# A change to a kernel

A Trainium2 kernel in raw Bass. Each change is traced through the code before it is run; then its result is given, and at the end why.

## The inputs

From the reference program:

~~~python
kernel_name = 'mk_cond_seq_d4_seqx_r8_4514a8'
~~~

The reference program's inputs, by name, type and shape:

~~~text
x: float32 [32, 128, 144]
cond_1152: float32 [32, 144]
L0_cond_w_mod: float32 [144, 864]
L0_cond_b_mod: float32 [864]
L0_cond_w_qkv: float32 [144, 432]
L0_cond_b_qkv: float32 [432]
L0_cond_g_q: float32 [9]
L0_cond_g_k: float32 [9]
L0_cond_w_proj: float32 [144, 144]
L0_cond_b_proj: float32 [144]
L0_cond_w1: float32 [144, 576]
L0_cond_b1: float32 [576]
L0_cond_w2: float32 [576, 144]
L0_cond_b2: float32 [144]
L1_cond_P: float32 [144, 64]
L1_cond_W: float32 [2016, 144]
L1_cond_b: float32 [2016]
L2_cond_W_qkv: float32 [144, 432]
L2_cond_b_qkv: float32 [432]
L2_cond_W_proj: float32 [144, 144]
L2_cond_b_proj: float32 [144]
L2_cond_W_fc1: float32 [144, 576]
L2_cond_b_fc1: float32 [576]
L2_cond_W_fc2: float32 [576, 144]
L2_cond_b_fc2: float32 [144]
L2_cond_W_ada: float32 [144, 864]
L2_cond_b_ada: float32 [864]
L3_cond_w_adaln: float32 [144, 864]
L3_cond_b_adaln: float32 [864]
L3_cond_w_qkv: float32 [144, 432]
L3_cond_b_qkv: float32 [432]
L3_cond_w_proj: float32 [144, 144]
L3_cond_b_proj: float32 [144]
L3_cond_w_gate: float32 [144, 4]
L3_cond_w1: float32 [4, 144, 576]
L3_cond_b1: float32 [4, 576]
L3_cond_w2: float32 [4, 576, 144]
L3_cond_b2: float32 [4, 144]
~~~

## The kernel

This version passes the check below. Parts that the changes do not touch are left out, as marked.

~~~python
import numpy as np
from contextlib import ExitStack
import concourse.bass as bass
from concourse import mybir
F32 = mybir.dt.float32
F32R = mybir.dt.float32r
BF = mybir.dt.bfloat16
ALU = mybir.AluOpType
ACT = mybir.ActivationFunctionType
AX = mybir.AxisListType
B, T, C, NH, HD, FF, D = 32, 128, 144, 16, 9, 576, 64
G = 4
NG = B // G
NPAIR = B // 2
S_SQ = 12
SCALE = HD ** -0.5
EPS = 1e-6
SGC = 144
LAY = (0, 2, 3)
NE = {0: 1, 2: 1, 3: 4}
FCOLS = {l: NE[l] * FF + 64 for l in LAY}
NA = len(LAY) * B
NM = len(LAY) * NG
ROTS = {6: (0, 1), 7: (2, 3, 4, 5, 6, 7)}
X_PART = (0, 1, 2, 2, 3, 3, 3, 3)
PC = C + 4
SH_A, SC_A, G_A, SH_M, SC_M, G_M = range(6)
NQA, NVA, NT = 3, 4, 3
PIECES = []
# ... lines 30 to 32 left out
def last_piece(l, part):
    return max(j for j, p in enumerate(PIECES) if p[0] == l and p[1] == part)
def experts():
    return [(m, x) for m in range(NM) for x in range(NE[LAY[m // NG]])]
EXPERTS = experts()
HIDX = {mx: k for k, mx in enumerate(EXPERTS)}
FREED = {"xt": "xe", "qt": "qe", "kt": "ke", "mt": "me", "pv": "oe", "ga": "gc", "ot": "on", "nt": "ne", "pj": "py", "mxt": "mxe",
         "up": "ue", "gm": "gmc", "dn": "de", "rxt": "rxe", "ru": "rz", "rr": "rw", "rv": "re", "qb": "qc", "s1": "mx", "s2": "ex"}
IN_PLACE = ("mod", "rt", "qu", "e1", "e3", "e5", "e6", "e7", "sq")
BANKS = {"B": 4, "S": 2}
def freed_by(stage, i):
    if stage == "qkv":
        return "v" if i[0] < B else "r1", i
    return FREED[stage], i
def bank_kind(stage):
    if stage in ("s1", "s2"):
        return "S"
    return "B" if stage in FREED or stage == "qkv" or stage in IN_PLACE else None
def fit(steps):
    done, free, held, late = [], dict(BANKS), {}, []
    def place(step):
        stage, i = step
        kind = bank_kind(stage)
        if kind and not free[kind] or step in held and held[step] is None:
            return False
        done.append(step)
        if step in held:
            free[held.pop(step)] += 1
        if kind and stage not in IN_PLACE:
            free[kind] -= 1
            held[freed_by(stage, i)] = kind
        return True
    for step in steps:
        if bank_kind(step[0]) and step[0] not in IN_PLACE:
# ... lines 67 to 78 left out
PAIR = {"ln": (-2.1, -2.1, -2.1), "xh": (-1.85, -1.85, -1.85), "xt0": (-1.6, -1.6, -1.6), "xe0": (-1.5, -1.5, -1.5),
        "xt1": (-1.52, -1.52, -1.52), "xe1": (-1.42, -1.42, -1.42), "xs": (-1.3, -1.3, -1.3)}
TILE = {"qkv": (-0.95, -0.95, -0.95), "v": (-0.85, -0.85, -0.85), "n1": (-0.8, 0, 0), "n2": (-0.05, 0, 0),
        "h1": (0.05, -0.7, -0.7), "r1": (0.12, -0.63, -0.63), "h2": (0.19, -0.56, -0.56), "r2": (0.26, -0.49, -0.49),
        "qt": (0.36, 0.36, 0.36), "qe": (0.42, 0.42, 0.42), "kt": (0.44, 0.44, 0.44), "ke": (0.5, 0.5, 0.5),
        "s10": (0.62, 0.62, 0.62), "mx0": (0.68, 0.68, 0.68), "s11": (0.72, 0.72, 0.72), "mx1": (0.82, 0.82, 0.82),
        "mq": (0.95, 0.95, 0.95), "mt": (1.08, 1.08, 1.08), "me": (1.15, 1.15, 1.15), "s20": (1.25, 1.25, 1.25),
        "ex0": (1.31, 1.31, 1.31), "s21": (1.35, 1.35, 1.35), "ex1": (1.43, 1.43, 1.43), "pv": (1.56, 1.56, 1.56),
        "oe": (1.66, 1.66, 1.66), "ga": (1.5, 1.5, 1.5), "gc": (1.57, 1.57, 1.57), "ot": (1.8, 1.8, 1.8), "on": (1.86, 1.86, 1.86),
        "nt": (1.96, 1.96, 1.96), "ne": (2.02, 2.02, 2.02), "pj": (2.14, 2.14, 2.14), "py": (2.22, 2.22, 2.22)}
GROUP = {"mln": (0, 0, 0), "mxh": (0.25, 0.25, 0.25), "mxt": (0.4, 0.4, 0.4), "mxe": (0.48, 0.48, 0.48), "mxs": (1.0, 1.0, 1.0),
         "rt": (1.02, 1.02, 1.02)}
EXPERT = {"up": (1.2, 1.2, 1.2), "ue": (1.3, 1.3, 1.3), "ge": (2.15, 2.15, 2.15), "gm": (2.3, 2.3, 2.3), "gmc": (2.35, 2.35, 2.35),
          "dn": (2.38, 2.38, 2.38), "de": (2.6, 2.6, 2.6)}
STEP = {"mxt": (0.12, 0.12, 0.12), "up": (0.18, 0.18, 0.18), "dn": (0.45, 0.45, 0.45), "expert": (1.0, 1.0, 1.0)}
START = {"layer 2": 4.5, "layer 3": 4.5, "mlp": (2.6, 2.6, 2.6), "mlp last": (2.6, 2.6, 2.6), "mlp step": (3.0, 3.0, 4.0),
         "rot": 3.4, "rot step": 0.7, "qr": 0.1, "qr step": 0.48, "e1": -7.0, "e1 step": 0.5, "e2": -2.5, "e3": 1.0, "e5": 2.0, "e6": 3.0,
         "sq": 7.0, "sq step": 1.6, "q1": 0.12, "q2": 0.26}
def order():
    at = []
    def put(pos, stage, *i):
        at.append((pos, len(at), stage, i))
    def n_pos(n):
        return n + (0.0, START["layer 2"], START["layer 3"])[n // B]
# ... lines 103 to 113 left out
        for stage in ("ln", "xh", "xs"):
            put(p + PAIR[stage][l], stage, u)
        for stage in ("xt", "xe"):
# ... lines 117 to 132 left out
        for stage in ("mln", "mxh", "mxs") + (("rt",) if l == 2 else ()):
# ... lines 134 to 137 left out
        ne = NE[LAY[l]]
# ... lines 139 to 190 left out
    def __init__(self, engine):
        self.engine, self.met = engine, {}
    def wait_ge(self, sem, value):
        if value > self.met.get(sem, 0):
            self.met[sem] = value
            self.engine.wait_ge(SEM[sem], value)
SEM = {}
PER = {"xh": 2, "s1": 2, "mx": 2, "s2": 2, "ex": 2, "pv": 2, "mxh": G, "mxt": G, "mxe": 2 * G, "up": 5, "ue_v": 3, "ue_a": 2,
       "dn": 2, "gm": 2, "gmc": 2, "de": 2, "madd": 2, "rxt": G, "rxe_v": G, "rxe_a": G, "rv": 2, "re": 2, "sq": 4, "sqc": 4,
       "sqo": 4, "sqs": 4, "dm0": 32}
def at(name, i=0, k=0):
    return name, PER.get(name, 1) * i + k + 1
def program(nc, a, out):
    SEM.clear()
    st = ExitStack()
    with st:
        def sb(name, shape, dt=F32):
            return st.enter_context(nc.sbuf_tensor("s_" + name, shape, dt))
        def pst(name, shape, dt=F32):
            return st.enter_context(nc.psum_tensor("p_" + name, shape, dt))
        X = sb("X", [128, B, C])
        eye = sb("eye", [128, 128])
        eyeb = sb("eyeb", [128, 128], BF)
        e3 = sb("e3", [96, 32], BF)
# ... lines 215 to 217 left out
        WQ, WF, wp, packC, packP, w2, b1 = {}, {}, {}, {}, {}, {}, {}
# ... lines 219 to 229 left out
        with ExitStack() as early:
            def eb(name, shape):
                return early.enter_context(nc.sbuf_tensor("s_" + name, shape, F32))
            SC = eb("SC", [128, NPAIR, 2, D])
            RW1 = [eb(f"RW1{i}", [128, 512]) for i in range(2)]
            RW2 = [eb(f"RW2{i}", [128, 512]) for i in range(2)]
            VR = [eb(f"VR{i}", [32, 512]) for i in range(2)]
            HS = eb("HS", [128, NPAIR, D])
            CS2 = eb("CS2", [128, 32, HD])
            MRS = [eb(f"MRS{i}", [32, 4, 80]) for i in range(2)]
# ... lines 240 to 246 left out
            WE = eb("WM1", [128, 864]), eb("WM2", [17, 864])
            ZT, WZ = RW1
            Q2, Q3 = (RW2[i][:, 0:4 * D].rearrange("p (a b) -> p a b", a=4) for i in range(2))
        def split_tiles(name, n, width):
            return tuple(sb(f"{name}{x}{n}", [80 if x == "s" else 128, width], F32R) for x in "hls")
# ... lines 252 to 257 left out
        SG, SGS = sb("SG", [128, 2, SGC]), sb("SGS", [80, 2, SGC])
        MT1 = {l: sb(f"MT1{l}", [128, 4, B]) for l in LAY}
        MT2 = {l: sb(f"MT2{l}", [80, 4, B]) for l in LAY}
        MS = {l: sb(f"MS{l}", [96, 2 * C], BF) for l in LAY}
        QA = [sb(f"QA{i}", [128, NH, 64], BF) for i in range(NQA)]
        VA = [sb(f"VA{i}", [128, NH, 32]) for i in range(NVA)]
        KT = [sb(f"KT{i}", [128, 8, 128], BF) for i in range(NT)]
        QT = [sb(f"QT{i}", [128, 8, 128], BF) for i in range(NT)]
        MX = [sb(f"MX{i}", [128, 2, NH]) for i in range(2)]
        KA = [sb(f"KA{i}", [128, NH, 64], BF) for i in range(2)]
        RQ = [sb(f"RQ{i}", [128, 2, NH, HD]) for i in range(2)]
        CQ = [sb(f"CQ{i}", [128, 32, HD]) for i in range(2)]
        s32 = [sb(f"s32{i}", [128, 4, 32]) for i in range(2)]
        Pm = [sb(f"Pm{i}", [128, 1024]) for i in range(4)]
        OT = [sb(f"OT{i}", [128, 512]) for i in range(2)]
        ON = [sb(f"ON{i}", [128, C]) for i in range(2)]
        RD = [sb(f"RD{i}", [128, NH]) for i in range(2)]
        OF = [(sb(f"OF1{i}", [128, 128]), sb(f"OF2{i}", [17, 128])) for i in range(2)]
        GA = [sb(f"GA{i}", [128, C]) for i in range(2)]
        GM = [sb(f"GM{i}", [128, 2, C]) for i in range(2)]
        XTA = [split_tiles("XA", i, 256) for i in range(2)]
        XTM = split_tiles("XM", 0, 512)
        FA = (sb("FA1", [128, 256]), sb("FA2", [80, 256]))
        FM = (sb("FM1", [128, 512]), sb("FM2", [80, 512]))
        XHA, XHM = sb("XHA", [128, 2, 208]), sb("XHM", [128, G, 208])
        STA, STM = sb("STA", [128, 2, 6]), sb("STM", [128, G, 6])
        MVA, MVM = sb("MVA", [128, 2, 2]), sb("MVM", [128, G, 2])
        VEA, VEM = sb("VEA", [128, 2, 2]), sb("VEM", [128, 2, G])
        H = [sb(f"H{i}", [128, 5, 512]) for i in range(2)]
        MA = [CQ[i][:].rearrange("p a b -> p (a b)").rearrange("p (n c) -> p n c", n=2) for i in range(2)]
        rt, rw, rt3 = sb("rt", [128, 8, 16]), sb("rw", [128, 2, 16]), sb("rt3", [128, 2, 64])
        WM = [(Pm[0][:, :], Pm[1][0:17, :]), (WE[0][:, :], WE[1][:, :])]
        MR = [H[0][0:32, 2 * i:2 * i + 2, :].rearrange("p a b -> p (a b)") for i in range(2)]
        MODS = {0: (WM[0], MR[0], MRS[0]), 2: (WM[1], MR[1], MRS[1]), 3: (WM[1], MR[1], MRS[1])}
        SB = [pst(f"S{i}", [128, 1024]) for i in range(2)]
        BK = [pst(f"B{i}", [128, 512]) for i in range(4)]
        vsc = nc.dram_tensor("vscratch", (B, 4096), F32, kind="Internal").ap()
        for name in ("d_cond d_eye d_mod0 d_mod2 d_mod3 d_e3 d_half d_x0 d_x1 d_x2 d_x3 d_gqk d_qr d_eye2 d_ltm d_pp0 d_pp2 d_pp3 d_pc0 d_pc2 "
                     "d_pc3 d_sg0 d_sg1 z_qa z_va z_ka z_of z_xh mod_ok z_st z_misc c_eyeb c_e3 sil_a sil mod_mm mod_cp mod_rs mod_t "
                     "mod_tv mod_s wc wh wl dseq ln_v ln_p xh xt xe1a xe1v xe2 xsh xsl qkv v cc n1 n1p n2 h1 r1 h2 r2 qt qe kt ke s1 "
# ... lines 298 to 300 left out
            SEM[name] = st.enter_context(nc.semaphore("m_" + name))
        ORDER = order()
# ... lines 303 to 360 left out
        bank, bank_free = {}, {}
        idle = {"B": [(t, None) for t in BK], "S": [(t, None) for t in SB]}
        held = {}
        for stage, i in ORDER:
# ... lines 365 to 375 left out
        def x_ready(l, b):
            if l == 0:
                return f"d_x{X_PART[b // G]}", 16
            if l == 2:
                return at("re", b // G, b % 2)
            return at("madd", NG + b // G, (b % G) // 2)
# ... lines 382 to 458 left out
        def gpsimd_program(e):
            w = Waits(e)
            for t in QA:
                e.memset(t[:], 0.0).then_inc(SEM["z_qa"], 1)
            for k, t in enumerate(VA):
                e.memset(t[:], 0.0).then_inc(SEM["z_misc"], 1)
                w.wait_ge("z_misc", k + 1)
                e.memset(t[:, :, HD:HD + 1], 1.0).then_inc(SEM["z_va"], 1)
            for k, t in enumerate(KA):
                e.memset(t[:], 0.0).then_inc(SEM["z_misc"], 1)
                w.wait_ge("z_misc", NVA + k + 1)
                e.memset(t[:, :, 54:57], 1.0).then_inc(SEM["z_ka"], 1)
            e.memset(XHA[:], 0.0).then_inc(SEM["z_xh"], 1)
            e.memset(XHM[:], 0.0).then_inc(SEM["z_xh"], 1)
            e.memset(halfp[:], 0.5).then_inc(SEM["z_st"], 1)
            e.memset(sc[:], 0.0).then_inc(SEM["z_st"], 1)
            w.wait_ge("d_half", 16)
            for stage, i in ORDER:
                if stage == "ln":
                    u = i[0]
                    w.wait_ge(*at("ln_v", u))
                    e.tensor_tensor(VEA[:, 1, :], VEA[:, 0, :], half[:, 0:2], ALU.pow).then_inc(SEM["ln_p"], 1)
                elif stage == "n1":
                    n = i[0]
                    w.wait_ge(*at("n1", n))
                    e.tensor_tensor(s32[n % 2][:, 3, :], s32[n % 2][:, 2, :], half[:, :], ALU.pow).then_inc(SEM["n1p"], 1)
                elif stage == "py":
                    n = i[0]
                    w.wait_ge(*at("py", n))
                    e.tensor_tensor(X[:, n % B, :], X[:, n % B, :], GA[n % 2][:], ALU.add).then_inc(SEM["xa"], 1)
                elif stage == "mln":
                    m = i[0]
                    w.wait_ge(*at("mln", m))
                    e.tensor_tensor(VEM[:, 1, :], VEM[:, 0, :], half[:, 0:G], ALU.pow).then_inc(SEM["mlp"], 1)
                elif stage == "de":
                    m, x, hf = i
                    if x == NE[LAY[m // NG]] - 1:
                        w.wait_ge(*at("de", HIDX[m, x], hf))
                        b = G * (m % NG) + 2 * hf
                        e.tensor_tensor(X[:, b:b + 2, :], X[:, b:b + 2, :], GM[hf][:], ALU.add).then_inc(SEM["madd"], 1)
                elif stage == "q1":
                    w.wait_ge(*at("q1", i[0]))
                    e.tensor_tensor(sc[:, 1:2], sc[:, 0:1], halfp[:, :], ALU.pow).then_inc(SEM["qp"], 1)
                elif stage == "sq":
                    k, n = i
                    r = slice(4 * n, 4 * n + 4)
                    w.wait_ge(*at("sqo", k, n))
                    e.tensor_scalar(SC[:, r, 0, :], HS[:, r, :], 2.0, None, ALU.mult).then_inc(SEM["sqs"], 1)
        def scalar_program(e):
            w = Waits(e)
            w.wait_ge("d_cond", 32)
            e.activation(ex1[:], condT1[:], ACT.Exp, scale=-1.0).then_inc(SEM["sil_a"], 1)
            e.activation(ex2[:], condT2[0:16, :], ACT.Exp, scale=-1.0).then_inc(SEM["sil_a"], 1)
            def bc(x, n):
                return x.unsqueeze(2).to_broadcast([128, NH, n, HD])
            def modulate(l, f, b, dst1, dst2, bk, s1, v1, s2, v2):
                w.wait_ge(*at("mod_ok", LAY.index(l)))
                if l == 0:
                    e.activation(dst1, bk[:, 0:128], ACT.Identity, bias=MT1[l][:, f, b:b + 1],
                                 scale=MT1[l][:, f + 1, b:b + 1]).then_inc(SEM[s1], 1)
                else:
                    w.wait_ge(s1, v1)
                e.activation(dst2, bk[0:80, 128:256], ACT.Identity, bias=MT2[l][:, f, b:b + 1],
                             scale=MT2[l][:, f + 1, b:b + 1]).then_inc(SEM[s2], 1)
            for stage, i in ORDER:
# ... lines 524 to 531 left out
                elif stage == "wt":
# ... lines 533 to 535 left out
                    W_ = (WQ if part == "q" else WF)[l]
# ... lines 537 to 572 left out
                elif stage == "h1":
# ... lines 574 to 577 left out
                    else:
                        w.wait_ge(*at("qkv", n))
                        src = bank["qkv", i][:, 0:288].rearrange("p (w h d) -> p w h d", w=2, d=HD)
                    w.wait_ge("z_qa", NQA)
                    w.wait_ge("z_ka", 2)
                    if n >= NQA:
                        w.wait_ge(*at("mt", n - NQA))
                    qs = QA[n % NQA][:, :, 0:54].rearrange("p h (s d) -> p h s d", d=HD)
                    ks = KA[n % 2][:, :, 0:54].rearrange("p h (s d) -> p h s d", d=HD)
                    e.copy(qs[:, :, 0:5:2, :], bc(src[:, 0], 3))
                    if n >= 2:
                        w.wait_ge(*at("kt", n - 2))
                    e.copy(ks[:, :, 3:6, :], bc(src[:, 1], 3)).then_inc(SEM["h1"], 1)
                elif stage == "h2":
                    n = i[0]
                    qs = QA[n % NQA][:, :, 0:54].rearrange("p h (s d) -> p h s d", d=HD)
                    ks = KA[n % 2][:, :, 0:54].rearrange("p h (s d) -> p h s d", d=HD)
                    w.wait_ge(*at("r1", n))
                    e.copy(qs[:, :, 1:4:2, :], bc(RQ[n % 2][:, 0], 2))
                    e.copy(ks[:, :, 0:2, :], bc(RQ[n % 2][:, 1], 2)).then_inc(SEM["h2"], 1)
                elif stage == "ke":
                    n = i[0]
                    w.wait_ge(*at("kt", n))
                    if n >= NT:
                        w.wait_ge(*at("s2", n - NT, 1))
                    e.copy(KT[n % NT][:], bank["kt", i][:, :].bitcast(BF).rearrange("p (j t) -> p j t", j=8)).then_inc(SEM["ke"], 1)
                elif stage == "me" and i[0] < B:
                    n = i[0]
                    w.wait_ge(*at("mt", n))
                    w.wait_ge(*at("s1", n, 1))
                    e.copy(QT[n % NT][:], bank["mt", i][:, :].bitcast(BF).rearrange("p (j t) -> p j t", j=8)).then_inc(SEM["mea"], 1)
                elif stage == "ex":
# ... lines 610 to 730 left out
        def vector_program(e):
            w = Waits(e)
            chain = [0]
            def link(ins):
                chain[0] += 1
                ins.then_inc(SEM["dseq"], 1)
            def after():
                w.wait_ge("dseq", chain[0])
# ... lines 739 to 745 left out
            w.wait_ge("d_eye", 16)
            e.tensor_copy(eyeb[:], eye[:]).then_inc(SEM["c_eyeb"], 1)
            w.wait_ge("sil_a", 2)
            for k, (cT, ex, sT, n) in enumerate(((condT1, ex1, sT1, 128), (condT2, ex2, sT2, 16))):
                link(e.tensor_scalar(ex[0:n, :], ex[0:n, :], 1.0, None, ALU.add))
# ... lines 751 to 753 left out
                e.tensor_tensor(sT[0:n, :], ex[0:n, :], cT[0:n, :], ALU.mult).then_inc(SEM["sil"], 1)
            w.wait_ge("d_e3", 16)
            e.tensor_copy(e3[:], e3f[:]).then_inc(SEM["c_e3"], 1)
            def stats(bs, ST, MV, VE, done):
                for k, b in enumerate(bs):
                    link(e.bn_stats(ST[:, k, :], X[:, b, :]))
                after()
                for k in range(len(bs)):
                    link(e.bn_aggr(MV[:, k, :], ST[:, k, :]))
                after()
                e.tensor_scalar(VE[:, 0, :], MV[:, :, 1], EPS, None, ALU.add).then_inc(SEM[done], 1)
            def normal(bs, MV, VE, XH, done):
                for k, b in enumerate(bs):
                    m_, r_ = MV[:, k, 0:1], VE[:, 1, k:k + 1]
                    link(e.tensor_scalar(XH[:, k, 0:128], X[:, b, 0:128], m_, r_, ALU.subtract, ALU.mult))
                    e.tensor_scalar(XH[:, k, 128:208].rearrange("p (a c) -> p a c", c=16)[:, 0:5:2, :],
                                    X[:, b, 128:144].unsqueeze(1).to_broadcast([128, 3, 16]), m_, r_, ALU.subtract,
                                    ALU.mult).then_inc(SEM[done], 1)
            for stage, i in ORDER:
# ... lines 773 to 807 left out
                    e.tensor_copy(MT2[l][:, :, :], bv[0:80, :, 32:64]).then_inc(SEM["mod_tv"], 1)
# ... lines 809 to 811 left out
                    e.tensor_scalar(MT2[l][:, 1:4:2, :], MT2[l][:, 1:4:2, :], 1.0, None, ALU.add).then_inc(SEM["mod_ok"], 1)
                elif stage == "wt":
# ... lines 814 to 816 left out
                    W_ = (WQ if part == "q" else WF)[l]
# ... lines 818 to 855 left out
                    e.tensor_scalar(FA[0][:, 128 * k:128 * k + 128], bank["xt", i][:, 0:128], MT1[l][:, 1, b:b + 1],
                                    MT1[l][:, 0, b:b + 1], ALU.mult, ALU.add).then_inc(SEM["xe1v"], 1)
                elif stage == "xs":
                    u = i[0]
                    XT = XTA[u % 2]
# ... lines 861 to 876 left out
                    e.tensor_scalar(s[:, 2, :], s[:, 0, :], 1.0 / HD, EPS, ALU.mult, ALU.add).then_inc(SEM["n1"], 1)
# ... lines 878 to 884 left out
                    e.tensor_tensor(CQ[n % 2][:], CQ[n % 2][:], gqk[:], ALU.mult).then_inc(SEM["n2"], 1)
                elif stage == "r1":
# ... lines 887 to 891 left out
                    qs = QA[n % NQA][:, :, 0:54].rearrange("p h (s d) -> p h s d", d=HD)
                    ks = KA[n % 2][:, :, 0:54].rearrange("p h (s d) -> p h s d", d=HD)
                    w.wait_ge(*at("h1", n))
                    if n >= 2:
                        w.wait_ge(*at("h2", n - 2))
                    link(e.tensor_tensor(RQ[n % 2][:, 0], src[:, 0], qs[:, :, 0, :], ALU.subtract))
                    e.tensor_tensor(RQ[n % 2][:, 1], src[:, 1], ks[:, :, 3, :], ALU.subtract).then_inc(SEM["r1"], 1)
                elif stage == "r2":
                    n = i[0]
                    qs = QA[n % NQA][:, :, 0:54].rearrange("p h (s d) -> p h s d", d=HD)
                    ks = KA[n % 2][:, :, 0:54].rearrange("p h (s d) -> p h s d", d=HD)
                    w.wait_ge(*at("h2", n))
                    link(e.memset(QA[n % NQA][:, :, 54:57], 0.0))
                    link(e.tensor_tensor(qs[:, :, 5, :], RQ[n % 2][:, 0], qs[:, :, 1, :], ALU.subtract))
                    e.tensor_tensor(ks[:, :, 2, :], RQ[n % 2][:, 1], ks[:, :, 0, :], ALU.subtract).then_inc(SEM["r2"], 1)
                elif stage == "qe":
                    n = i[0]
                    w.wait_ge(*at("qt", n))
                    if n >= NT:
                        w.wait_ge(*at("s2", n - NT, 1))
                    e.tensor_copy(QT[n % NT][:], bank["qt", i][:, :].bitcast(BF).rearrange("p (j t) -> p j t", j=8)).then_inc(
                        SEM["qe"], 1)
                elif stage == "mx":
                    n, hw = i
                    w.wait_ge(*at("s1", n, hw))
                    e.tensor_reduce(MX[n % 2][:, 0, :].rearrange("p (w j r) -> p w r j", w=2, r=2)[:, hw],
                                    bank["s1", i][:, :].rearrange("p (r j k) -> p r j k", r=2, j=4), AX.X, ALU.max,
                                    negate=True).then_inc(SEM["mx"], 1)
                elif stage == "mq":
                    n = i[0]
                    f, q = MX[n % 2], QA[n % NQA]
                    w.wait_ge(*at("mx", n, 1))
                    w.wait_ge(*at("qt", n))
                    link(e.tensor_copy(q[:, :, 54], f[:, 0, :]))
                    after()
                    link(e.tensor_tensor(f[:, 1, :], f[:, 0, :], q[:, :, 54], ALU.subtract))
                    after()
                    link(e.tensor_copy(q[:, :, 55], f[:, 1, :]))
                    after()
                    e.tensor_tensor(q[:, :, 56], f[:, 1, :], q[:, :, 55], ALU.subtract).then_inc(SEM["mq"], 1)
                elif stage == "me" and i[0] >= B:
                    n = i[0]
                    w.wait_ge(*at("mt", n))
                    w.wait_ge(*at("s1", n, 1))
                    e.tensor_copy(QT[n % NT][:], bank["mt", i][:, :].bitcast(BF).rearrange("p (j t) -> p j t", j=8)).then_inc(
                        SEM["mev"], 1)
# ... lines 938 to 952 left out
                    e.tensor_copy(OF[n % 2][0][:, :], bank["nt", i][:, 0:128]).then_inc(SEM["ne1"], 1)
# ... lines 954 to 957 left out
                    e.tensor_tensor(GA[n % 2][:], bank["pj", i][:, 0:C], GA[n % 2][:], ALU.mult).then_inc(SEM["py"], 1)
# ... lines 959 to 982 left out
                    e.tensor_scalar(FM[0][:, 128 * k:128 * k + 128], bank["mxt", i][:, 0:128], MT1[l][:, 3, b:b + 1],
                                    MT1[l][:, 2, b:b + 1], ALU.mult, ALU.add).then_inc(SEM["mxe1v"], 1)
# ... lines 985 to 993 left out
                elif stage == "rt":
                    m = i[0] - 2 * NG
                    R = lambda j: rt[:, j, :]
# ... lines 997 to 1044 left out
                        e.tensor_scalar(H[k % 2][0:n, c, :], bank["up", i][0:n, :], b1[l][0:n, 5 * x + c:5 * x + c + 1], None,
                                        ALU.add).then_inc(SEM["ue_v"], 1)
# ... lines 1047 to 1053 left out
                        e.tensor_tensor(GM[hf][:], yv, GM[hf][:], ALU.mult).then_inc(SEM["de"], 1)
# ... lines 1055 to 1071 left out
                            e.tensor_tensor(GM[hf][:], MA[hf], GM[hf][:], ALU.mult).then_inc(SEM["de"], 1)
# ... lines 1073 to 1125 left out
                    e.tensor_tensor(HS[:, r, :], HS[:, r, :], bank["e3", i][:, 0:256].rearrange("p (a b) -> p a b", a=4),
                                    ALU.subtract).then_inc(SEM["e3v"], 1)
# ... lines 1128 to 1166 left out
        def tensor_program(e):
            w = Waits(e)
            w.wait_ge("d_eye", 16)
            def take(stage, i):
                for f in bank_free[stage, i]:
                    w.wait_ge(*f)
                return bank[stage, i]
            def mm_split(o, X_, W_, m, n, swap):
                for j, (x_, w_) in enumerate(((0, 0), (1, 0), (0, 1), (2, 2))):
                    x, y = X_[x_][:, m], W_[w_][:, n]
                    r = e.matmul(o, x if swap else y, y if swap else x, start=(j == 0), stop=(j == 3))
                return r
            def gate(l, bs, k, bk):
                w.wait_ge(*at("mod_s", LAY.index(l)))
                w.wait_ge("c_e3", 1)
                for n, b in enumerate(bs):
                    r = e.matmul(bk[:, 256 * n:256 * n + C], e3[:, b:b + 1].to_broadcast([96, 128]), MS[l][:, C * k:C * k + C],
                                 start=True, stop=True)
                return r
            def turn(src, bk):
                pb = bk[:, :].bitcast(BF)
                for j in range(8):
                    r = e.transpose(pb[:, 128 * j:128 * j + 128], src[:, 2 * j:2 * j + 2, :].rearrange("p a b -> p (a b)"), eyeb[:, :])
                return r
            for stage, i in ORDER:
# ... lines 1192 to 1223 left out
                elif stage == "qt":
                    n = i[0]
                    bk = take(stage, i)
                    w.wait_ge("c_eyeb", 1)
                    w.wait_ge(*at("r2", n))
                    turn(QA[n % NQA], bk).then_inc(SEM["qt"], 1)
                elif stage == "kt":
                    n = i[0]
                    bk = take(stage, i)
                    w.wait_ge(*at("r2", n))
                    turn(KA[n % 2], bk).then_inc(SEM["kt"], 1)
                elif stage == "s1":
                    n, hw = i
                    bk = take(stage, i)
                    w.wait_ge(*at("qe", n))
                    w.wait_ge(*at("ke", n))
                    for hh in range(8):
                        h = 8 * hw + hh
                        r, c = 64 * (h % 2), 512 * (h % 2) + 128 * (hh // 2)
                        ins = e.matmul(bk[:, c:c + 128], QT[n % NT][r:r + 64, h // 2, :], KT[n % NT][r:r + 64, h // 2, :], start=True,
                                       stop=True)
                    ins.then_inc(SEM["s1"], 1)
                elif stage == "mt":
                    n = i[0]
                    bk = take(stage, i)
                    w.wait_ge(*at("mq", n))
                    turn(QA[n % NQA], bk).then_inc(SEM["mt"], 1)
                elif stage == "s2":
                    n, hw = i
                    bk = take(stage, i)
                    w.wait_ge(*(at("mea", n) if n < B else at("mev", n - B)))
                    for hh in range(8):
                        h = 8 * hw + hh
                        r, c = 64 * (h % 2), 512 * (h % 2) + 128 * (hh // 2)
                        ins = e.matmul(bk[:, c:c + 128], KT[n % NT][r:r + 64, h // 2, :], QT[n % NT][r:r + 64, h // 2, :], start=True,
                                       stop=True)
                    ins.then_inc(SEM["s2"], 1)
                elif stage == "pv":
# ... lines 1262 to 1264 left out
                    for h in range(NH):
                        hw, hh = divmod(h, 8)
                        c = 512 * (h % 2) + 128 * (hh // 2)
                        w.wait_ge(*at("ex", n, hw))
                        ins = e.matmul(bk[32 * (h % 4):32 * (h % 4) + 32, 128 * (h // 4):128 * (h // 4) + 128], VA[n % NVA][:, h, :],
                                       Pm[(2 * n + hw) % 4][:, c:c + 128], start=True, stop=True)
                        if hh == 7:
                            ins.then_inc(SEM["pv"], 1)
                elif stage == "ga":
                    n = i[0]
# ... lines 1275 to 1440 left out
def layout(inputs):
# ... lines 1442 to 1445 left out
    def rows(w, b):
        return np.concatenate([w, b[None, :]], 0)
# ... lines 1448 to 1450 left out
    for l, (pre, *ns) in names.items():
        wm, bm, wq, bq, wp, bp, w1, b1, w2, b2 = (g[pre + n] for n in ns)
# ... lines 1453 to 1456 left out
        z = np.zeros((1, n * FF), f)
# ... lines 1458 to 1463 left out
        gate = np.concatenate([g["L3_cond_w_gate"], np.zeros((1, 4), f)], 0) if l == 3 else np.zeros((C + 1, 4), f)
        a[f"proj{l}"] = np.concatenate([rows(wp, bp), gate], 1)
# ... lines 1466 to 1474 left out
    a["gqk"] = np.concatenate([np.tile(g["L0_cond_g_q"], NH), np.tile(g["L0_cond_g_k"], NH)])[None, :]
# ... lines 1476 to 1495 left out
def kernel(**inputs):
    from concourse import bacc
    from concourse.bass_utils import run_bass_kernel_spmd
    nc = bacc.Bacc("TRN2", target_bir_lowering=False, num_devices=1)
    arrays, aps = {}, {}
    for k, v in layout(inputs).items():
        arrays["in_" + k] = v
        aps[k] = nc.dram_tensor("in_" + k, v.shape, mybir.dt.from_np(v.dtype), kind="ExternalInput").ap()
    out = nc.dram_tensor("out_0", (B, T, C), F32, kind="ExternalOutput").ap()
    program(nc, aps, out)
    r = run_bass_kernel_spmd(nc, [arrays], core_ids=[0])
    return r.results[0]["out_0"]
~~~

## The check

Each version is built for the chip and then run in the instruction-level simulator with its race detector on. The run must end, and the outputs must be finite and agree with the reference within bounds. A version can fail by a data race, a semaphore race, a deadlock, NaN or inf, wrong values, a read of memory that it has not written, or a refusal by the build. The simulator fills memory that was never written with NaN and refuses most reads of bytes that still belong to an earlier tile.

## Change 1, to the kernel above

~~~diff
--- before.py
+++ after.py
@@ -25,7 +25,8 @@
 X_PART = (0, 1, 2, 2, 3, 3, 3, 3)
 PC = C + 4
 SH_A, SC_A, G_A, SH_M, SC_M, G_M = range(6)
-NQA, NVA, NT = 3, 4, 3
+NQK, NVA, NT = 3, 4, 3
+KAT = 548
 PIECES = []
 for l_, part_, width_ in ((0, "q", 432), (0, "f", FCOLS[0]), (2, "q", 432), (2, "f", FCOLS[2]), (3, "q", 432),
                           (3, "f", FCOLS[3])):
@@ -76,24 +77,24 @@
                     break
     assert not late, late[:8]
     return done
-PAIR = {"ln": (-2.1, -2.1, -2.1), "xh": (-1.85, -1.85, -1.85), "xt0": (-1.6, -1.6, -1.6), "xe0": (-1.5, -1.5, -1.5),
-        "xt1": (-1.52, -1.52, -1.52), "xe1": (-1.42, -1.42, -1.42), "xs": (-1.3, -1.3, -1.3)}
-TILE = {"qkv": (-0.95, -0.95, -0.95), "v": (-0.85, -0.85, -0.85), "n1": (-0.8, 0, 0), "n2": (-0.05, 0, 0),
-        "h1": (0.05, -0.7, -0.7), "r1": (0.12, -0.63, -0.63), "h2": (0.19, -0.56, -0.56), "r2": (0.26, -0.49, -0.49),
-        "qt": (0.36, 0.36, 0.36), "qe": (0.42, 0.42, 0.42), "kt": (0.44, 0.44, 0.44), "ke": (0.5, 0.5, 0.5),
-        "s10": (0.62, 0.62, 0.62), "mx0": (0.68, 0.68, 0.68), "s11": (0.72, 0.72, 0.72), "mx1": (0.82, 0.82, 0.82),
-        "mq": (0.95, 0.95, 0.95), "mt": (1.08, 1.08, 1.08), "me": (1.15, 1.15, 1.15), "s20": (1.25, 1.25, 1.25),
-        "ex0": (1.31, 1.31, 1.31), "s21": (1.35, 1.35, 1.35), "ex1": (1.43, 1.43, 1.43), "pv": (1.56, 1.56, 1.56),
-        "oe": (1.66, 1.66, 1.66), "ga": (1.5, 1.5, 1.5), "gc": (1.57, 1.57, 1.57), "ot": (1.8, 1.8, 1.8), "on": (1.86, 1.86, 1.86),
-        "nt": (1.96, 1.96, 1.96), "ne": (2.02, 2.02, 2.02), "pj": (2.14, 2.14, 2.14), "py": (2.22, 2.22, 2.22)}
-GROUP = {"mln": (0, 0, 0), "mxh": (0.25, 0.25, 0.25), "mxt": (0.4, 0.4, 0.4), "mxe": (0.48, 0.48, 0.48), "mxs": (1.0, 1.0, 1.0),
+PAIR = {"ln": (-2.1, -2.529, -2.119), "xh": (-1.85, -2.279, -1.869), "xt0": (-1.6, -2.034, -1.665), "xe0": (-1.5, -1.934, -1.565),
+        "xt1": (-1.52, -1.954, -1.602), "xe1": (-1.42, -1.854, -1.502), "xs": (-1.3, -1.756, -1.387)}
+TILE = {"qkv": (-0.95, -0.95, -0.95), "v": (-0.834, -0.85, -0.876), "n1": (-0.8, 0, -0.026), "n2": (-0.05, 0, -0.026),
+        "h1": (0.05, -0.7, -0.726), "r1": (0.12, -0.63, -0.656), "qt": (0.36, 0.36, 0.334), "qe": (0.42, 0.42, 0.394), "kt": (0.44, 0.44, 0.414), "ke": (0.5, 0.5, 0.474),
+        "s10": (0.62, 0.62, 0.594), "mx0": (0.68, 0.68, 0.654), "s11": (0.72, 0.72, 0.694), "mx1": (0.82, 0.82, 0.794),
+        "mq": (0.95, 0.95, 0.924), "mt": (1.08, 1.08, 1.069), "me": (1.15, 1.15, 1.139), "s20": (1.249, 1.25, 1.239),
+        "ex0": (1.309, 1.31, 1.284), "s21": (1.349, 1.35, 1.324), "ex1": (1.625, 1.43, 1.404), "pv": (1.755, 1.616, 1.534),
+        "oe": (1.956, 1.716, 1.634), "ga": (1.796, 1.556, 1.474), "gc": (1.866, 1.626, 1.544), "ot": (2.096, 1.856, 1.774),
+        "on": (2.156, 1.916, 1.834), "nt": (2.256, 1.995, 1.986), "ne": (2.316, 2.055, 2.046), "pj": (2.436, 2.175, 2.336),
+        "py": (2.516, 2.255, 2.416)}
+GROUP = {"mln": (0, 0, 0), "mxh": (0.218, 0.218, 0.061), "mxt": (0.4, 0.4, 0.4), "mxe": (0.48, 0.48, 0.48), "mxs": (1, 1, 1),
          "rt": (1.02, 1.02, 1.02)}
-EXPERT = {"up": (1.2, 1.2, 1.2), "ue": (1.3, 1.3, 1.3), "ge": (2.15, 2.15, 2.15), "gm": (2.3, 2.3, 2.3), "gmc": (2.35, 2.35, 2.35),
-          "dn": (2.38, 2.38, 2.38), "de": (2.6, 2.6, 2.6)}
-STEP = {"mxt": (0.12, 0.12, 0.12), "up": (0.18, 0.18, 0.18), "dn": (0.45, 0.45, 0.45), "expert": (1.0, 1.0, 1.0)}
-START = {"layer 2": 4.5, "layer 3": 4.5, "mlp": (2.6, 2.6, 2.6), "mlp last": (2.6, 2.6, 2.6), "mlp step": (3.0, 3.0, 4.0),
-         "rot": 3.4, "rot step": 0.7, "qr": 0.1, "qr step": 0.48, "e1": -7.0, "e1 step": 0.5, "e2": -2.5, "e3": 1.0, "e5": 2.0, "e6": 3.0,
-         "sq": 7.0, "sq step": 1.6, "q1": 0.12, "q2": 0.26}
+EXPERT = {"up": (1.2, 1.194, 1.2), "ue": (1.3, 1.3, 1.3), "ge": (2.147, 2.15, 2.15), "gm": (2.297, 2.242, 2.3),
+          "gmc": (2.352, 2.422, 2.512), "dn": (2.377, 2.487, 2.577), "de": (2.597, 2.7, 2.762)}
+STEP = {"mxt": (0.12, 0.12, 0.12), "up": (0.18, 0.18, 0.18), "dn": (0.45, 0.346, 0.541), "expert": (1, 1, 1)}
+START = {"layer 2": 4.5, "layer 3": 4.5, "mlp": (2.6, 2.6, 2.6), "mlp last": (2.6, 2.6, 2.6), "mlp step": (3, 3, 4), "rot": 3.4,
+         "rot step": 0.7, "qr": 0.1, "qr step": 0.48, "e1": -7, "e1 step": 0.373, "e2": -2.5, "e3": 1, "e5": 2, "e6": 3, "sq": 7,
+         "sq step": 1.6, "q1": 0.12, "q2": 0.26}
 def order():
     at = []
     def put(pos, stage, *i):
@@ -259,13 +260,11 @@
         MT1 = {l: sb(f"MT1{l}", [128, 4, B]) for l in LAY}
         MT2 = {l: sb(f"MT2{l}", [80, 4, B]) for l in LAY}
         MS = {l: sb(f"MS{l}", [96, 2 * C], BF) for l in LAY}
-        QA = [sb(f"QA{i}", [128, NH, 64], BF) for i in range(NQA)]
+        QK = [sb(f"QK{i}", [128, 2 * KAT + 18], F32R) for i in range(NQK)]
         VA = [sb(f"VA{i}", [128, NH, 32]) for i in range(NVA)]
-        KT = [sb(f"KT{i}", [128, 8, 128], BF) for i in range(NT)]
-        QT = [sb(f"QT{i}", [128, 8, 128], BF) for i in range(NT)]
+        KT = [sb(f"KT{i}", [128, 4, 128], F32R) for i in range(NT)]
+        QT = [sb(f"QT{i}", [128, 4, 128], F32R) for i in range(NT)]
         MX = [sb(f"MX{i}", [128, 2, NH]) for i in range(2)]
-        KA = [sb(f"KA{i}", [128, NH, 64], BF) for i in range(2)]
-        RQ = [sb(f"RQ{i}", [128, 2, NH, HD]) for i in range(2)]
         CQ = [sb(f"CQ{i}", [128, 32, HD]) for i in range(2)]
         s32 = [sb(f"s32{i}", [128, 4, 32]) for i in range(2)]
         Pm = [sb(f"Pm{i}", [128, 1024]) for i in range(4)]
@@ -293,8 +292,8 @@
         BK = [pst(f"B{i}", [128, 512]) for i in range(4)]
         vsc = nc.dram_tensor("vscratch", (B, 4096), F32, kind="Internal").ap()
         for name in ("d_cond d_eye d_mod0 d_mod2 d_mod3 d_e3 d_half d_x0 d_x1 d_x2 d_x3 d_gqk d_qr d_eye2 d_ltm d_pp0 d_pp2 d_pp3 d_pc0 d_pc2 "
-                     "d_pc3 d_sg0 d_sg1 z_qa z_va z_ka z_of z_xh mod_ok z_st z_misc c_eyeb c_e3 sil_a sil mod_mm mod_cp mod_rs mod_t "
-                     "mod_tv mod_s wc wh wl dseq ln_v ln_p xh xt xe1a xe1v xe2 xsh xsl qkv v cc n1 n1p n2 h1 r1 h2 r2 qt qe kt ke s1 "
+                     "d_pc3 d_sg0 d_sg1 z_qk z_va z_of z_xh mod_ok z_st z_misc c_eyeb c_e3 sil_a sil mod_mm mod_cp mod_rs mod_t "
+                     "mod_tv mod_s wc wh wl dseq ln_v ln_p xh xt xe1a xe1v xe2 xsh xsl qkv v cc n1 n1p n2 h1 r1 qt qe kt ke s1 "
                      "mx mq mt mea mev s2 ex pv oe ga gc ot on nt ne1 ne2 pj py xa mln mlp mxh mxt mxe1a mxe1v mxe2 mxsh mxsh2 mxsl rt rtv rtd rta up "
                      "ue_v ue_a ge gm gmc dn de madd rxt rxe_v rxe_a ru rz rr rw rv re qb qc q1 qp q2a q2b d_u qu quc e1 e1c d_vr0 d_vr1 "
                      "d_hs d_rw0 d_rw1 e3 e3v e4v e5 e5a e6t e6 e6v e7 e7v sq sqc sqo sqs sqb ef out xsh2").split():
@@ -373,6 +372,17 @@
                     idle[kind].append((bank[use], use))
                 else:
                     held[freed_by(stage, i)] = kind, use
+        def stack(n, part):
+            return QK[n % NQK][:, KAT * part:KAT * part + 512].rearrange("p (h s) -> p h s", s=32)
+        def both(n, stride, first):
+            v = QK[n % NQK][:, 0:2 * stride].rearrange("p (w x) -> p w x", w=2)[:, :, first:first + 512]
+            return v.rearrange("p w (h s) -> p w h s", s=32)
+        def low_parts(n):
+            return both(n, KAT - 18, 18)[:, :, :, 0:HD]
+        def high_parts(n):
+            return both(n, KAT, HD)[:, :, :, 0:HD]
+        def high_twice(n):
+            return both(n, KAT + HD, 0)[:, :, :, 0:2 * HD].rearrange("p w h (s d) -> p w h s d", d=HD)
         def x_ready(l, b):
             if l == 0:
                 return f"d_x{X_PART[b // G]}", 16
@@ -458,16 +468,14 @@
             w.wait_ge("out", 16 * NG)
         def gpsimd_program(e):
             w = Waits(e)
-            for t in QA:
-                e.memset(t[:], 0.0).then_inc(SEM["z_qa"], 1)
-            for k, t in enumerate(VA):
-                e.memset(t[:], 0.0).then_inc(SEM["z_misc"], 1)
+            for k in range(NVA):
+                e.memset(VA[k][:], 0.0).then_inc(SEM["z_misc"], 1)
                 w.wait_ge("z_misc", k + 1)
-                e.memset(t[:, :, HD:HD + 1], 1.0).then_inc(SEM["z_va"], 1)
-            for k, t in enumerate(KA):
-                e.memset(t[:], 0.0).then_inc(SEM["z_misc"], 1)
+                e.memset(VA[k][:, :, HD:HD + 1], 1.0).then_inc(SEM["z_va"], 1)
+            for k in range(NQK):
+                e.memset(QK[k][:], 0.0).then_inc(SEM["z_misc"], 1)
                 w.wait_ge("z_misc", NVA + k + 1)
-                e.memset(t[:, :, 54:57], 1.0).then_inc(SEM["z_ka"], 1)
+                e.memset(stack(k, 1)[:, :, 27:29], 1.0).then_inc(SEM["z_qk"], 1)
             e.memset(XHA[:], 0.0).then_inc(SEM["z_xh"], 1)
             e.memset(XHM[:], 0.0).then_inc(SEM["z_xh"], 1)
             e.memset(halfp[:], 0.5).then_inc(SEM["z_st"], 1)
@@ -509,8 +517,6 @@
             w.wait_ge("d_cond", 32)
             e.activation(ex1[:], condT1[:], ACT.Exp, scale=-1.0).then_inc(SEM["sil_a"], 1)
             e.activation(ex2[:], condT2[0:16, :], ACT.Exp, scale=-1.0).then_inc(SEM["sil_a"], 1)
-            def bc(x, n):
-                return x.unsqueeze(2).to_broadcast([128, NH, n, HD])
             def modulate(l, f, b, dst1, dst2, bk, s1, v1, s2, v2):
                 w.wait_ge(*at("mod_ok", LAY.index(l)))
                 if l == 0:
@@ -578,34 +584,22 @@
                     else:
                         w.wait_ge(*at("qkv", n))
                         src = bank["qkv", i][:, 0:288].rearrange("p (w h d) -> p w h d", w=2, d=HD)
-                    w.wait_ge("z_qa", NQA)
-                    w.wait_ge("z_ka", 2)
-                    if n >= NQA:
-                        w.wait_ge(*at("mt", n - NQA))
-                    qs = QA[n % NQA][:, :, 0:54].rearrange("p h (s d) -> p h s d", d=HD)
-                    ks = KA[n % 2][:, :, 0:54].rearrange("p h (s d) -> p h s d", d=HD)
-                    e.copy(qs[:, :, 0:5:2, :], bc(src[:, 0], 3))
-                    if n >= 2:
-                        w.wait_ge(*at("kt", n - 2))
-                    e.copy(ks[:, :, 3:6, :], bc(src[:, 1], 3)).then_inc(SEM["h1"], 1)
-                elif stage == "h2":
-                    n = i[0]
-                    qs = QA[n % NQA][:, :, 0:54].rearrange("p h (s d) -> p h s d", d=HD)
-                    ks = KA[n % 2][:, :, 0:54].rearrange("p h (s d) -> p h s d", d=HD)
-                    w.wait_ge(*at("r1", n))
-                    e.copy(qs[:, :, 1:4:2, :], bc(RQ[n % 2][:, 0], 2))
-                    e.copy(ks[:, :, 0:2, :], bc(RQ[n % 2][:, 1], 2)).then_inc(SEM["h2"], 1)
+                    w.wait_ge("z_qk", NQK)
+                    if n >= NQK:
+                        w.wait_ge(*at("kt", n - NQK))
+                        w.wait_ge(*at("mt", n - NQK))
+                    e.copy(high_twice(n), src.unsqueeze(3).to_broadcast([128, 2, NH, 2, HD])).then_inc(SEM["h1"], 1)
                 elif stage == "ke":
                     n = i[0]
                     w.wait_ge(*at("kt", n))
                     if n >= NT:
                         w.wait_ge(*at("s2", n - NT, 1))
-                    e.copy(KT[n % NT][:], bank["kt", i][:, :].bitcast(BF).rearrange("p (j t) -> p j t", j=8)).then_inc(SEM["ke"], 1)
+                    e.copy(KT[n % NT][:], bank["kt", i][:, :].rearrange("p (j t) -> p j t", j=4)).then_inc(SEM["ke"], 1)
                 elif stage == "me" and i[0] < B:
                     n = i[0]
                     w.wait_ge(*at("mt", n))
                     w.wait_ge(*at("s1", n, 1))
-                    e.copy(QT[n % NT][:], bank["mt", i][:, :].bitcast(BF).rearrange("p (j t) -> p j t", j=8)).then_inc(SEM["mea"], 1)
+                    e.copy(QT[n % NT][:], bank["mt", i][:, :].rearrange("p (j t) -> p j t", j=4)).then_inc(SEM["mea"], 1)
                 elif stage == "ex":
                     n, hw = i
                     w.wait_ge(*at("s2", n, hw))
@@ -889,51 +883,34 @@
                         src = CQ[n % 2][:].rearrange("p (w h) d -> p w h d", w=2)
                     else:
                         src = bank["qkv", i][:, 0:288].rearrange("p (w h d) -> p w h d", w=2, d=HD)
-                    qs = QA[n % NQA][:, :, 0:54].rearrange("p h (s d) -> p h s d", d=HD)
-                    ks = KA[n % 2][:, :, 0:54].rearrange("p h (s d) -> p h s d", d=HD)
                     w.wait_ge(*at("h1", n))
-                    if n >= 2:
-                        w.wait_ge(*at("h2", n - 2))
-                    link(e.tensor_tensor(RQ[n % 2][:, 0], src[:, 0], qs[:, :, 0, :], ALU.subtract))
-                    e.tensor_tensor(RQ[n % 2][:, 1], src[:, 1], ks[:, :, 3, :], ALU.subtract).then_inc(SEM["r1"], 1)
-                elif stage == "r2":
-                    n = i[0]
-                    qs = QA[n % NQA][:, :, 0:54].rearrange("p h (s d) -> p h s d", d=HD)
-                    ks = KA[n % 2][:, :, 0:54].rearrange("p h (s d) -> p h s d", d=HD)
-                    w.wait_ge(*at("h2", n))
-                    link(e.memset(QA[n % NQA][:, :, 54:57], 0.0))
-                    link(e.tensor_tensor(qs[:, :, 5, :], RQ[n % 2][:, 0], qs[:, :, 1, :], ALU.subtract))
-                    e.tensor_tensor(ks[:, :, 2, :], RQ[n % 2][:, 1], ks[:, :, 0, :], ALU.subtract).then_inc(SEM["r2"], 1)
+                    e.tensor_tensor(low_parts(n), src, high_parts(n).bitcast(F32), ALU.subtract).then_inc(SEM["r1"], 1)
                 elif stage == "qe":
                     n = i[0]
                     w.wait_ge(*at("qt", n))
                     if n >= NT:
                         w.wait_ge(*at("s2", n - NT, 1))
-                    e.tensor_copy(QT[n % NT][:], bank["qt", i][:, :].bitcast(BF).rearrange("p (j t) -> p j t", j=8)).then_inc(
+                    e.tensor_copy(QT[n % NT][:], bank["qt", i][:, :].rearrange("p (j t) -> p j t", j=4)).then_inc(
                         SEM["qe"], 1)
                 elif stage == "mx":
                     n, hw = i
                     w.wait_ge(*at("s1", n, hw))
-                    e.tensor_reduce(MX[n % 2][:, 0, :].rearrange("p (w j r) -> p w r j", w=2, r=2)[:, hw],
+                    e.tensor_reduce(MX[n % 2][:, 0, :].rearrange("p (j w r) -> p w r j", w=2, r=2)[:, hw],
                                     bank["s1", i][:, :].rearrange("p (r j k) -> p r j k", r=2, j=4), AX.X, ALU.max,
                                     negate=True).then_inc(SEM["mx"], 1)
                 elif stage == "mq":
                     n = i[0]
-                    f, q = MX[n % 2], QA[n % NQA]
+                    f, q = MX[n % 2], stack(n, 0)
                     w.wait_ge(*at("mx", n, 1))
                     w.wait_ge(*at("qt", n))
-                    link(e.tensor_copy(q[:, :, 54], f[:, 0, :]))
-                    after()
-                    link(e.tensor_tensor(f[:, 1, :], f[:, 0, :], q[:, :, 54], ALU.subtract))
-                    after()
-                    link(e.tensor_copy(q[:, :, 55], f[:, 1, :]))
-                    after()
-                    e.tensor_tensor(q[:, :, 56], f[:, 1, :], q[:, :, 55], ALU.subtract).then_inc(SEM["mq"], 1)
+                    link(e.tensor_copy(q[:, :, 27], f[:, 0, :]))
+                    after()
+                    e.tensor_tensor(q[:, :, 28], f[:, 0, :], q[:, :, 27].bitcast(F32), ALU.subtract).then_inc(SEM["mq"], 1)
                 elif stage == "me" and i[0] >= B:
                     n = i[0]
                     w.wait_ge(*at("mt", n))
                     w.wait_ge(*at("s1", n, 1))
-                    e.tensor_copy(QT[n % NT][:], bank["mt", i][:, :].bitcast(BF).rearrange("p (j t) -> p j t", j=8)).then_inc(
+                    e.tensor_copy(QT[n % NT][:], bank["mt", i][:, :].rearrange("p (j t) -> p j t", j=4)).then_inc(
                         SEM["mev"], 1)
                 elif stage == "on":
                     n = i[0]
@@ -1183,10 +1160,10 @@
                     r = e.matmul(bk[:, 256 * n:256 * n + C], e3[:, b:b + 1].to_broadcast([96, 128]), MS[l][:, C * k:C * k + C],
                                  start=True, stop=True)
                 return r
-            def turn(src, bk):
-                pb = bk[:, :].bitcast(BF)
-                for j in range(8):
-                    r = e.transpose(pb[:, 128 * j:128 * j + 128], src[:, 2 * j:2 * j + 2, :].rearrange("p a b -> p (a b)"), eyeb[:, :])
+            def turn(n, part, bk):
+                for j in range(4):
+                    c = KAT * part + 128 * j
+                    r = e.transpose(bk[:, 128 * j:128 * j + 128], QK[n % NQK][:, c:c + 128].bitcast(F32), eye[:, :])
                 return r
             for stage, i in ORDER:
                 if stage == "mod":
@@ -1224,50 +1201,48 @@
                 elif stage == "qt":
                     n = i[0]
                     bk = take(stage, i)
-                    w.wait_ge("c_eyeb", 1)
-                    w.wait_ge(*at("r2", n))
-                    turn(QA[n % NQA], bk).then_inc(SEM["qt"], 1)
+                    w.wait_ge(*at("r1", n))
+                    turn(n, 0, bk).then_inc(SEM["qt"], 1)
                 elif stage == "kt":
                     n = i[0]
                     bk = take(stage, i)
-                    w.wait_ge(*at("r2", n))
-                    turn(KA[n % 2], bk).then_inc(SEM["kt"], 1)
+                    w.wait_ge(*at("r1", n))
+                    turn(n, 1, bk).then_inc(SEM["kt"], 1)
                 elif stage == "s1":
                     n, hw = i
                     bk = take(stage, i)
                     w.wait_ge(*at("qe", n))
                     w.wait_ge(*at("ke", n))
                     for hh in range(8):
-                        h = 8 * hw + hh
-                        r, c = 64 * (h % 2), 512 * (h % 2) + 128 * (hh // 2)
-                        ins = e.matmul(bk[:, c:c + 128], QT[n % NT][r:r + 64, h // 2, :], KT[n % NT][r:r + 64, h // 2, :], start=True,
-                                       stop=True)
+                        j, r = divmod(hh, 2)
+                        c, q = 512 * r + 128 * j, slice(32 * (2 * hw + r), 32 * (2 * hw + r) + 27)
+                        ins = e.matmul(bk[:, c:c + 128], QT[n % NT][q, j, :], KT[n % NT][q, j, :], start=True, stop=True)
                     ins.then_inc(SEM["s1"], 1)
                 elif stage == "mt":
                     n = i[0]
                     bk = take(stage, i)
                     w.wait_ge(*at("mq", n))
-                    turn(QA[n % NQA], bk).then_inc(SEM["mt"], 1)
+                    turn(n, 0, bk).then_inc(SEM["mt"], 1)
                 elif stage == "s2":
                     n, hw = i
                     bk = take(stage, i)
                     w.wait_ge(*(at("mea", n) if n < B else at("mev", n - B)))
                     for hh in range(8):
-                        h = 8 * hw + hh
-                        r, c = 64 * (h % 2), 512 * (h % 2) + 128 * (hh // 2)
-                        ins = e.matmul(bk[:, c:c + 128], KT[n % NT][r:r + 64, h // 2, :], QT[n % NT][r:r + 64, h // 2, :], start=True,
-                                       stop=True)
+                        j, r = divmod(hh, 2)
+                        c, q = 512 * r + 128 * j, slice(32 * (2 * hw + r), 32 * (2 * hw + r) + 29)
+                        ins = e.matmul(bk[:, c:c + 128], KT[n % NT][q, j, :], QT[n % NT][q, j, :], start=True, stop=True)
                     ins.then_inc(SEM["s2"], 1)
                 elif stage == "pv":
                     n = i[0]
                     bk = take(stage, i)
                     w.wait_ge(*at("v", n))
-                    for h in range(NH):
-                        hw, hh = divmod(h, 8)
-                        c = 512 * (h % 2) + 128 * (hh // 2)
+                    for k in range(NH):
+                        hw, hh = divmod(k, 8)
+                        j, r = divmod(hh, 2)
+                        c = 512 * r + 128 * j
                         w.wait_ge(*at("ex", n, hw))
-                        ins = e.matmul(bk[32 * (h % 4):32 * (h % 4) + 32, 128 * (h // 4):128 * (h // 4) + 128], VA[n % NVA][:, h, :],
-                                       Pm[(2 * n + hw) % 4][:, c:c + 128], start=True, stop=True)
+                        ins = e.matmul(bk[32 * (k % 4):32 * (k % 4) + 32, 128 * (k // 4):128 * (k // 4) + 128],
+                                       VA[n % NVA][:, 4 * j + 2 * hw + r, :], Pm[(2 * n + hw) % 4][:, c:c + 128], start=True, stop=True)
                         if hh == 7:
                             ins.then_inc(SEM["pv"], 1)
                 elif stage == "ga":
@@ -1454,6 +1429,7 @@
         if l != 3:
             w1, b1, w2, b2 = w1[None], b1[None], w2[None], b2[None]
         n = len(w1)
+        heads = np.arange(C).reshape(4, 2, 2, HD).transpose(1, 0, 2, 3).reshape(C)
         z = np.zeros((1, n * FF), f)
         m = np.concatenate([rows(wq, bq), np.concatenate([w1.transpose(1, 0, 2).reshape(C, n * FF), z], 0),
                             np.zeros((C + 1, 64), f)], 1)
@@ -1462,7 +1438,7 @@
         ms[64:80] = m[128:144]
         a[f"main{l}"], a[f"mains{l}"] = m[0:128], ms
         gate = np.concatenate([g["L3_cond_w_gate"], np.zeros((1, 4), f)], 0) if l == 3 else np.zeros((C + 1, 4), f)
-        a[f"proj{l}"] = np.concatenate([rows(wp, bp), gate], 1)
+        a[f"proj{l}"] = np.concatenate([rows(wp[heads], bp), gate], 1)
         ww = np.zeros((n, 5, 128, C), f)
         ww[:, 0:4] = w2[:, 0:512].reshape(n, 4, 128, C)
         ww[:, 4, 0:64] = w2[:, 512:576]
~~~

### Trace

1. Hunks in order.
 - Constants: `NQA` becomes `NQK = 3`, and `KAT = 548` is new.
 - Schedule tables: "h2" and "r2" leave `TILE`; other positions shift.
 - Tiles: `QA`, `KA`, `RQ` go; `QK` (3 tiles of 1114 F32R) arrives; `KT`/`QT` become [128,4,128] F32R.
 - Semaphores: `z_qa`, `z_ka`, `h2`, `r2` go; `z_qk` is new.
 - Views: `stack`, `low_parts`, `high_parts`, `high_twice`.
 - GpSimd: memsets of `QK`. Scalar: `h1` is one copy, `h2` is gone, `ke`/`me` reshape.
 - Vector: `r1` is one subtract, `r2` is gone, `mx` has a new head order, `mq` has two parts.
 - Tensor: fp32 `turn`, `s1`/`s2` on 32-row tiles, `pv` in new head order.
 - Layout: `wp[heads]`.

2. View arithmetic. `stack(n,0)` is columns 0..511 and `stack(n,1)` is 548..1059, 32 per head.
 - `high_twice`: stride 557, first 0. Q starts at 0 (slots 0..17). K starts at 557 = 548+9 (slots 9..26). The view ends at 2*557 = 1114, exactly the tile width.
 - `high_parts`: stride 548, first 9, so Q slots 9..17 and K 557, slots 9..17.
 - `low_parts`: stride 530, first 18, so Q slots 18..26 and K 530+18 = 548, slots 0..8. Its slice 18..530 fits a stride of 530.
 - Q is [hi, hi, lo] and K is [lo, hi, hi], so the 27-term product is hi·lo + hi·hi + lo·hi. Only lo·lo is dropped.

3. Who writes slots 27..31? The first memset zeroes all 1114 columns, then `stack(k, 1)[:, :, 27:29]` gets 1.0. `z_misc` reaches 4 after the VA tiles; the waits for QK are 5, 6, 7, each on the preceding memset's own increment. `h1` waits `z_qk` >= 3, which needs all three final memsets. K's ones survive, since `h1` ends at slot 26 and `r1` writes 0..8. No unwritten byte reaches a transpose.

4. Q slots 27 and 28 are no longer cleared for each tile. Does n=3 use old maxima from n=0? `qt` transposes them, but `s1` takes `32*(2*hw+r)` to `+27`, leaving rows 27 and 28 out. `s2` takes 29 rows after `mq` and `mt` refresh them. Stale finite values are never multiplied.

5. Reuse of `QK[n % 3]`. For n=3, `h1` waits `kt` 1 and `mt` 1; for n=50, 48 each; for n=95, 93 each.
 - `mt` waits `mq`, which waits `qt`; `kt` waits `r1`. All earlier readers and writers of the slot are therefore behind `h1`.
 - `r1` waits `h1(n)` before reading highs and writing lows.
 - `qt` and `kt` wait `r1(n)`.
 - `mq(n)` may overlap `kt(n)`: it writes columns below 512 and `kt` reads 548..1059. These are disjoint.
 - The removed `h2(n-2)` wait protected `RQ`, which no longer exists.

6. Does a removed wait expose the `qkv` bank or `CQ`? `r1` is still the last of this pair to read the source, after `h1`, and `freed_by` still names `r1` for n >= 32. The removed `h2` and `r2` read only `RQ` and the stacks. Nothing about the source's lifetime rested on them.

7. `h1` operand: destination [128,2,16,2,9], source the same with a zero step. That is four free dims. The Trainium skill's SBUF page describes an operand as a start address with step/count pairs in the 4-D tensor layout, the partition apart. The (s,d) steps 9 and 1 also collapse to 18 contiguous, and the source's (w,h) steps 144 and 9 collapse to 32 by 9, so each side can be three dims. Whether Activate takes four unmerged is not stated, so a small build risk remains. `r1` has three free dims on each operand, fitting the 3-D tensor_tensor form, with at most one PSUM input.

8. `turn`: four fp32 transposes of 128 columns against fp32 `eye`, 512 fp32 in total, one bank. `d_eye` is waited at the head of the tensor program, so losing the `c_eyeb` wait there is harmless. Block j holds heads 4j..4j+3, landing at rows 0, 32, 64, 96. The copies into F32R `QT`/`KT` round values that are already F32R parts.

9. `s1`/`s2` row tiles and banks. hw=0: r=0 is rows 0, bank half 0; r=1 is rows 32, half 1. hw=1: rows 64 and 96, halves 0 and 1. Could two row tiles write one bank at once, the collision that the PSUM page of the Trainium skill warns of? Within one step each bank sees one row tile. The next use of an S tile goes through `take`, after its reader. Row starts 0/32/64/96 are legal by the TensorE page. The depth is 27 or 29 in a 32-row tile.

10. Head order. The score block at 512r+128j of half hw is head 4j+2hw+r. `mx` stores through `(j w r)`, selects hw and leaves (r, j), matching the input (r, j, k). For hw=1, r=1, j=3 this gives index 15 and rows 96 of block 3: head 15. `mq` then indexes natural heads.

11. `pv`: k=8hw+2j+r reads Pm at 512r+128j and VA head 4j+2hw+r, output slot k. k=5 gives j=2, r=1, head 9. `heads` reshapes C to (j,w,r,d) and transposes to (w,j,r,d): position 5 is w=0, j=2, r=1, head 9. `wp[heads]` matches, for every layer. The gate columns stay unpermuted. The printed lines do not show which operand multiplies them; a router fed by the modulated x needs natural order.

12. `mq`: slot 27 gets the rounded negated max, `after()` waits `dseq`, then slot 28 gets the difference. Two F32R parts are close to fp32, and any common residue cancels in the softmax. `QT` is overwritten by `me` only after `s1(n,1)`; `KT` by `ke` only after `s2(n-3,1)`.

13. Space: new QK 3*4456 = 13368 bytes; removed 6144+4096+2304 = 12544. The tile sizes grow by 824 bytes per partition; the total cannot be formed.

14. Schedule: for layers 2 and 3, `py` (2.255, 2.416) stays before mlp at 2.6, as does 2.516 in layer 0. `kt(n-3)` and `mt(n-3)` lie before `h1(n)`: n-1.92 against n-0.7. `order()` and `fit` are partly left out, so their treatment of the missing stages and new positions is undecided.

15. Weighing: no fault follows from the printed lines. The riskiest new access is the `h1` overwrite of a shared Q/K slot, closed by the waits on `kt` and `mt` of n - NQK. The remaining doubt lies in the four-dim copy and the retuned positions. The forecast is a pass.

Verdict before the run: it passes the check (chance of passing: 82 in 100).

### Result

The version was refused by the build.

~~~text
AssertionError: memset: ap has dtype dt.float32r, which MEMSET cannot write (the compiler back end fails NEFF generation with NCC_IXCG864, an ISA check); memset a float32 bitcast of the access pattern instead, ap.bitcast(dt.float32), which fills it with the constant's float32 bits (a float32r matmul truncates the low 12 mantissa bits of whatever the tile holds)
  line 1481, in kernel: program(nc, aps, out)
  line 1412, in program: block.gpsimd(gpsimd_program)
  line 476, in gpsimd_program: e.memset(QK[k][:], 0.0).then_inc(SEM["z_misc"], 1)
~~~

## Trying a fix

The message names line 476, `e.memset(QK[k][:], 0.0)`: its access pattern is float32r, which MEMSET cannot write. The change set this off by allocating `QK` with `F32R`. The removed `QA` and `KA` were `BF`, so their memsets built. Step 3 followed the values and the semaphore counts of these memsets, not their dtype. The slip recurs at once: `stack(k, 1)[:, :, 27:29]` is a view of the same tile and keeps float32r, so the memset of 1.0 would be refused next. The printed memset of `VA` is float32. A repair can give both memsets a float32 pattern over the same bytes. A bitcast at those two places does that and leaves `QK` float32r, so the copies and subtracts still round their parts as the change intends.

~~~diff
--- before.py
+++ after.py
@@ -474,7 +474,7 @@
                 e.memset(VA[k][:, :, HD:HD + 1], 1.0).then_inc(SEM["z_va"], 1)
             for k in range(NQK):
-                e.memset(QK[k][:], 0.0).then_inc(SEM["z_misc"], 1)
+                e.memset(QK[k][:].bitcast(F32), 0.0).then_inc(SEM["z_misc"], 1)
                 w.wait_ge("z_misc", NVA + k + 1)
-                e.memset(stack(k, 1)[:, :, 27:29], 1.0).then_inc(SEM["z_qk"], 1)
+                e.memset(stack(k, 1)[:, :, 27:29].bitcast(F32), 1.0).then_inc(SEM["z_qk"], 1)
             e.memset(XHA[:], 0.0).then_inc(SEM["z_xh"], 1)
             e.memset(XHM[:], 0.0).then_inc(SEM["z_xh"], 1)
~~~

Both memsets now name float32, and the two types are four bytes wide, so shapes, addresses, waits and space are unchanged. The constants 0.0 and 1.0 have zero low mantissa bits, so truncation costs nothing. The build stopped in the GpSimd program, so later code is still unproved: the four-dimensional `h1` copy, the 27-row and 29-row float32r matmuls, and the retuned order. These doubts weigh more than the patch; a pass is likely. Chance of passing: 80 in 100.

The patched version passed the check.

The run confirms that both memsets build as float32 and that the rest of the change passes with them, including the four-dimensional `h1` copy, the 27-row and 29-row float32r matmuls and the retuned order; the patched version was not run on a chip. The patch cures the fault for the check, adds no order and gives up no part of the change. The printed lines show no other place to mend.

## Why change 1 failed

The deciding rule is that an access pattern carries its tile's dtype and the builder accepts no float32r pattern in a MEMSET. The rule comes from the message, which names the back end's ISA check. It judges the pattern's dtype and not the constant. The cast is harmless to the data: 0.0 is all zero bits and 1.0 has zero low mantissa bits, so the truncation in a float32r matmul changes neither. Before the change, `QA` and `KA` were BF, and no printed line memsets an F32R tile.

On a chip. The build refuses this version, so no program exists and nothing reaches a chip.

The trace in hindsight. Step 3 left out the deciding question. It asked "Who writes slots 27..31?", answered with the two memsets, and checked only coverage, the values and the `z_misc` and `z_qk` counts, which are right. It did not ask whether MEMSET may write the tile's dtype, although step 1 had recorded `QK` as F32R. The new code itself gave a hint: `high_parts(n).bitcast(F32)`, `q[:, :, 27].bitcast(F32)` and the operand of `e.transpose` are all cast back, while the memsets are not. Steps 7 and 8 took up the operands of the copy, the subtract and the transposes but passed over the memset. Step 15 therefore forecast a pass for a version that does not build, and it placed the remaining doubt in the copy and the retuned positions.

Step 5 is wrong that `mq(n)` may overlap `kt(n)`. `mq(n)` waits for `mx` of n, which waits for `s1` of n, which waits for `ke` of n, which waits for `kt` of n, so `mq(n)` always follows `kt(n)`. The disjoint columns that the step names are right but are not needed, and its conclusion that the slot is safe stands.

Step 12's "close to fp32" holds: if the first part keeps 12 of the 24 significant bits, the remainder has at most 12 and fits in the second part.

Step 7's doubt over the four-dim `h1` copy did not come true: the patched version keeps that copy unchanged and passes.

To carry over. When a tile's dtype becomes float32r, check every instruction that writes it, the initial memsets included, against what that instruction may write. This builder refuses a float32r memset and accepts the same bytes through `.bitcast(F32)`.
